# Feed-forward matmul moved to float32r with a high/low operand split, its scratch buffers, and an earlier start for the next batch's first norm

A Trainium2 kernel in Tile, reviewed for correctness before it was run.

## The reference

~~~python
import numpy as np
import jax
import jax.numpy as jnp
def _softmax(x, axis=-1):
    return jax.nn.softmax(x, axis=axis)
def _gelu(x):
    return jax.nn.gelu(x, approximate=True)
def _silu(x):
    return jax.nn.silu(x)
def _sigmoid(x):
    return jax.nn.sigmoid(x)
def _layernorm(x, axis=-1, eps=1e-05):
    m = jnp.mean(x, axis=axis, keepdims=True)
    v = jnp.var(x, axis=axis, keepdims=True)
    return (x - m) / jnp.sqrt(v + eps)
def _scatter_add(tgt, idx, src, axis=0):
    return tgt.at[idx].add(src)
def _segment_sum(src, seg, n):
    return jax.ops.segment_sum(src, seg, n)
kernel_name = 'mk_decoder_preln_d1_seqx_r2_f0b5b6'
def setup_inputs(seed: int=0):
    np.random.seed(seed)
    _w = jnp.asarray
    def _rec_inputs():
        import jax
        import jax.numpy as jnp
        _rk = jax.random.key(seed)
        x = 7.22e-05 + 1 * jax.random.normal(jax.random.fold_in(_rk, 1), (2, 2048, 512), jnp.float32)
        _lenS = 2048 - jax.random.randint(jax.random.fold_in(_rk, 7), (2,), 0, max(1, 2048 // 4) + 1, jnp.int32)
        _lenS2 = 77 - jax.random.randint(jax.random.fold_in(_rk, 8), (2,), 0, max(1, 77 // 4) + 1, jnp.int32)
        _ctx_1024P = jax.random.normal(jax.random.fold_in(_rk, 11), (2, 16, 512), jnp.float32)
        _ctx_1024c = jax.random.dirichlet(jax.random.fold_in(_rk, 511), 0.3 * jnp.ones((16,), jnp.float32), (2, 77))
        _ctx_1024t = jnp.einsum('bsk,bkd->bsd', _ctx_1024c, _ctx_1024P)
        _ctx_1024t = _ctx_1024t * jax.lax.rsqrt(jnp.mean(jnp.square(_ctx_1024t)) + 1e-12) * 0.953939
        ctx_1024 = -4.77421e-07 + 0.031248 * (_ctx_1024t + 0.3 * jax.random.normal(jax.random.fold_in(_rk, 611), (2, 77, 512), jnp.float32))
        return (x, ctx_1024)
    x, ctx_1024 = _rec_inputs()
    def _L0_attn_setup():
        import jax, jax.numpy as jnp
        import numpy as np
        B, S, D, H = (4, 1024, 512, 16)
        DK = D // H
        def apply_rope(x, pos, inv_freq):
            sincos = pos[:, :, None].astype(jnp.float32) * inv_freq
            sin = jnp.repeat(jnp.sin(sincos), 2, axis=-1)[:, None]
            cos = jnp.repeat(jnp.cos(sincos), 2, axis=-1)[:, None]
            x_rot = jnp.stack([-x[..., 1::2], x[..., ::2]], axis=-1).reshape(x.shape)
            return x * cos + x_rot * sin
        key = jax.random.key(seed)
        ks = jax.random.split(key, 5)
        scale = 1.0 / np.sqrt(D)
        x = jax.random.normal(ks[0], (B, S, D), dtype=jnp.float32)
        W_q = jax.random.normal(ks[1], (D, D), dtype=jnp.float32) * scale
        W_k = jax.random.normal(ks[2], (D, D), dtype=jnp.float32) * scale
        W_v = jax.random.normal(ks[3], (D, D), dtype=jnp.float32) * scale
        W_o = jax.random.normal(ks[4], (D, D), dtype=jnp.float32) * scale
        return {'x': x, 'W_q': W_q, 'W_k': W_k, 'W_v': W_v, 'W_o': W_o}
    _L0_attn_all = _L0_attn_setup()
    _L0_attn_in = {k: v for k, v in _L0_attn_all.items() if k in ('W_q', 'W_k', 'W_v', 'W_o')}
    del _L0_attn_all
    def _L0_xattn_setup():
        import jax, jax.numpy as jnp
        import numpy as np
        E, T, H, F = (8, 512, 512, 2048)
        key = jax.random.key(seed)
        k1, k2, k3 = jax.random.split(key, 3)
        x = jax.random.normal(k1, (E, T, H), dtype=jnp.float32)
        w1 = jax.random.normal(k2, (E, F, H), dtype=jnp.float32) * (1.0 / np.sqrt(H))
        w2 = jax.random.normal(k3, (E, F, H), dtype=jnp.float32) * (1.0 / np.sqrt(F))
        return {'x': x, 'w1': w1, 'w2': w2}
    _L0_xattn_all = _L0_xattn_setup()
    _L0_xattn_in = {k: v for k, v in _L0_xattn_all.items() if k in ()}
    del _L0_xattn_all
    def _L0_ffn_setup():
        import jax, jax.numpy as jnp
        import numpy as np
        MAX_VAL = 100.0
        key = jax.random.key(seed)
        k1, k2, k3 = jax.random.split(key, 3)
        B, S, D_IN, D_OUT = (4, 4096, 512, 512)
        x = jax.random.normal(k1, (B, S, D_IN), dtype=jnp.float32)
        weights = jax.random.normal(k2, (D_OUT, D_IN), dtype=jnp.float32)
        scale = jnp.ones((D_OUT,), dtype=jnp.float32)
        bias = jax.random.normal(k3, (D_OUT,), dtype=jnp.float32)
        return {'x': x, 'weights': weights, 'scale': scale, 'bias': bias}
    _L0_ffn_all = _L0_ffn_setup()
    _L0_ffn_in = {k: v for k, v in _L0_ffn_all.items() if k in ('weights', 'scale', 'bias')}
    del _L0_ffn_all
    return {'x': x, 'ctx_1024': ctx_1024, 'L0_attn_W_q': _L0_attn_in['W_q'], 'L0_attn_W_k': _L0_attn_in['W_k'], 'L0_attn_W_v': _L0_attn_in['W_v'], 'L0_attn_W_o': _L0_attn_in['W_o'], 'L0_ffn_weights': _L0_ffn_in['weights'], 'L0_ffn_scale': _L0_ffn_in['scale'], 'L0_ffn_bias': _L0_ffn_in['bias']}
def reference(x, ctx_1024, L0_attn_W_q, L0_attn_W_k, L0_attn_W_v, L0_attn_W_o, L0_ffn_weights, L0_ffn_scale, L0_ffn_bias):
    import jax
    import jax.numpy as jnp
    def _L0_attn_ref(x, W_q, W_k, W_v, W_o):
        import jax, jax.numpy as jnp
        import numpy as np
        B, S, D, H = (4, 1024, 512, 16)
        DK = D // H
        def apply_rope(x, pos, inv_freq):
            sincos = pos[:, :, None].astype(jnp.float32) * inv_freq
            sin = jnp.repeat(jnp.sin(sincos), 2, axis=-1)[:, None]
            cos = jnp.repeat(jnp.cos(sincos), 2, axis=-1)[:, None]
            x_rot = jnp.stack([-x[..., 1::2], x[..., ::2]], axis=-1).reshape(x.shape)
            return x * cos + x_rot * sin
        b, s, _ = x.shape
        pos = jnp.arange(s)[None, :]
        inv_freq = 1.0 / 10000.0 ** (jnp.arange(0, DK, 2, dtype=jnp.float32) / DK)
        def proj(W):
            return (x @ W.T).reshape(b, s, H, DK).transpose(0, 2, 1, 3)
        Q = apply_rope(proj(W_q), pos, inv_freq)
        K = apply_rope(proj(W_k), pos, inv_freq)
        V = proj(W_v)
        scores = jnp.einsum('bhqd,bhkd->bhqk', Q, K) / jnp.sqrt(jnp.float32(DK))
        attn = jax.nn.softmax(scores, axis=-1)
        out = jnp.einsum('bhqk,bhkd->bhqd', attn, V)
        out = out.transpose(0, 2, 1, 3).reshape(b, s, D)
        return out @ W_o.T
    def _L0_xattn_ref(x, w1, w2):
        import jax, jax.numpy as jnp
        import numpy as np
        E, T, H, F = (8, 512, 512, 2048)
        h = jnp.einsum('eth,efh->etf', x, w1)
        g = jax.nn.gelu(h, approximate=True)
        out = jnp.einsum('etf,efh->eth', g, w2)
        return out
    def _L0_ffn_ref(x, weights, scale, bias):
        import jax, jax.numpy as jnp
        import numpy as np
        MAX_VAL = 100.0
        w = (weights >= 0.0).astype(x.dtype) * 2.0 - 1.0
        y = jnp.einsum('bsi,oi->bso', x, w)
        y = y * scale + bias
        y = jnp.clip(y, -MAX_VAL, MAX_VAL)
        return y
    x = x + _L0_attn_ref(_layernorm(x, axis=-1), L0_attn_W_q, L0_attn_W_k, L0_attn_W_v, L0_attn_W_o)
    x = x + _L0_xattn_ref(_layernorm(x, axis=-1), ctx_1024, ctx_1024)
    x = x + _L0_ffn_ref(_layernorm(x, axis=-1), L0_ffn_weights, L0_ffn_scale, L0_ffn_bias)
    return x
_drawn_inputs = setup_inputs
def setup_inputs(seed=0):
    import zlib
    import numpy as np
    out = dict(_drawn_inputs(seed))
    spreads = {'L0_ffn_scale': (1.0, 0.2)}
    factors = {}
    for name, (base, spread) in spreads.items():
        noise = np.random.default_rng([zlib.crc32(name.encode()), seed]).standard_normal(out[name].shape)
        drawn = base * np.exp(spread * noise) if base else spread * noise
        out[name] = jnp.asarray(drawn.astype(out[name].dtype))
    for name, factor in factors.items():
        out[name] = (out[name] * factor).astype(out[name].dtype)
    return out
~~~

## The kernel before

This version passed the check below.

~~~python
import math
from contextlib import ExitStack
import concourse.bass as bass
import concourse.tile as tile
from concourse import mybir
from concourse.masks import make_identity
from concourse._compat import with_exitstack
F32 = mybir.dt.float32
BF16 = mybir.dt.bfloat16
AF = mybir.ActivationFunctionType
ALU = mybir.AluOpType
AX = mybir.AxisListType
P = 128
B, S, D = 2, 2048, 512
H, DK = 16, 32
C = 77
ND = D // P
BLK = 512
NB = S // BLK
CPB = BLK // P
NCH = S // P
HQ = 256
NU = NB * ND * 2
STEPS = NCH // 2
AHEAD = STEPS + 2
SCALE = 1.0 / math.sqrt(DK)
EPS = 1e-5
MAX_VAL = 100.0
GELU_C = math.sqrt(2.0 / math.pi)
@with_exitstack
def decoder_layer(
    ctx: ExitStack,
    tc: tile.TileContext,
    x: bass.AP,
    ctx_kv: bass.AP,
    ctx_t: bass.AP,
    wq_t: bass.AP,
    wk_t: bass.AP,
    wv_t: bass.AP,
    wo_t: bass.AP,
    wf_t: bass.AP,
    f_scale: bass.AP,
    f_bias: bass.AP,
    rope_cos: bass.AP,
    rope_sin: bass.AP,
    out: bass.AP,
):
    nc = tc.nc
    const = ctx.enter_context(tc.tile_pool(name="const", bufs=1))
    kvq = ctx.enter_context(tc.tile_pool(name="kvq", bufs=1))
    xpool = ctx.enter_context(tc.tile_pool(name="xpool", bufs=2))
    xlate = ctx.enter_context(tc.tile_pool(name="xlate", bufs=4))
    big = ctx.enter_context(tc.tile_pool(name="big", bufs=3))
    sums = ctx.enter_context(tc.tile_pool(name="sums", bufs=3))
    work = ctx.enter_context(tc.tile_pool(name="work", bufs=5))
    small = ctx.enter_context(tc.tile_pool(name="small", bufs=2))
    ps_t = ctx.enter_context(tc.tile_pool(name="ps_t", bufs=4, space=bass.MemoryType.PSUM))
    ps_s = ctx.enter_context(tc.tile_pool(name="ps_s", bufs=3, space=bass.MemoryType.PSUM))
    ps_acc = ctx.enter_context(tc.tile_pool(name="ps_acc", bufs=1, space=bass.MemoryType.PSUM))
    def load_x(b, ch, pool=xpool):
        t = pool.tile([P, D], F32, tag="x", name=f"x_{b}_{ch}")
        nc.sync.dma_start(t, x[b, ch * P : (ch + 1) * P, :])
        return t
    def load_w(src, name):
        t = const.tile([P, ND, D], F32, tag=name, name=name)
        nc.sync.dma_start(t, src.rearrange("(i p) o -> p i o", p=P))
        return t
    def load_qkv():
        return [load_w(w, name) for w, name in ((wk_t, "wk"), (wq_t, "wq"), (wv_t, "wv"))]
    x_next = [load_x(0, 0), load_x(0, 1)]
    qkv = load_qkv()
    cos = const.tile([P, NCH, DK // 2], F32, tag="cos", name="cos")
    sin = const.tile([P, NCH, DK // 2], F32, tag="sin", name="sin")
    nc.sync.dma_start(cos, rope_cos.rearrange("(c p) d -> p c d", p=P))
    nc.sync.dma_start(sin, rope_sin.rearrange("(c p) d -> p c d", p=P))
    ident = const.tile([P, P], F32, tag="ident", name="ident")
    make_identity(nc, ident)
    ident_b = const.tile([P, P], BF16, tag="ident_b", name="ident_b")
    nc.vector.tensor_copy(ident_b, ident)
    ones_b = const.tile([P, P], BF16, tag="ones_b", name="ones_b")
    nc.vector.memset(ones_b, 1.0)
    ones = const.tile([P, DK], F32, tag="ones", name="ones")
    nc.vector.memset(ones, 1.0)
    minus_half = const.tile([P, CPB], F32, tag="minus_half", name="minus_half")
    nc.vector.memset(minus_half, -0.5)
    mts = []
    for n in range(2):
        mt = const.tile([P, 2, 4, DK], BF16, tag=f"mt{n}", name=f"mt{n}")
        nc.vector.memset(mt, 0.0)
        mts.append(mt)
    late = {}
    def late_loads():
        late["wo"] = load_w(wo_t, "wo")
        wf = load_w(wf_t, "wf")
        nc.vector.tensor_scalar(wf, wf, 0.0, 2.0, ALU.is_ge, ALU.mult)
        nc.vector.tensor_scalar_add(wf, wf, -1.0)
        late["wf"] = wf
        for name, src in (("fs", f_scale), ("fb", f_bias)):
            t = const.tile([P, D], F32, tag=name, name=name)
            nc.sync.dma_start(t, src.to_broadcast([P, D]))
            late[name] = t
    def load_ctx(b):
        t = const.tile([C, D], F32, tag="ctx", name=f"ctx_{b}")
        nc.sync.dma_start(t, ctx_kv[b])
        tt = const.tile([P, ND, C], F32, tag="ctxT", name=f"ctxT_{b}")
        nc.sync.dma_start(tt, ctx_t[b].rearrange("(i p) c -> p i c", p=P))
        late["ctx"] = t, tt
    def chunk_stats(xc, mv):
        st = small.tile([P, 6], F32, tag="st", name="st")
        nc.vector.bn_stats(st, xc)
        nc.vector.bn_aggr(mv, st)
    def stats_tile(n, tag=""):
        return small.tile([P, n, 4], F32, tag=f"stats{n}{tag}", name="stats")
    def scale_and_shift(engine, stats):
        y, off = stats[:, :, 2], stats[:, :, 3]
        engine.tensor_scalar(y, stats[:, :, 1], EPS, None, ALU.add)
        nc.gpsimd.tensor_tensor(y, y, minus_half[:, : stats.shape[1]], ALU.pow)
        engine.tensor_mul(off, stats[:, :, 0], y)
        engine.tensor_scalar(off, off, -1.0, None, ALU.mult)
        return y, off
    def norm(ahead, b, ch):
        xc = ahead.pop(0)
        stats = stats_tile(1)
        chunk_stats(xc, stats[:, 0, 0:2])
        y, off = scale_and_shift(nc.gpsimd, stats)
        xn = work.tile([P, D], F32, tag="w", name="xn")
        nc.scalar.activation(xn, xc, AF.Identity, bias=off, scale=y)
        if ch + 2 < NCH:
            ahead.append(load_x(b, ch + 2))
        return xn
    def turn(xn):
        pt = ps_t.tile([P, ND, P], F32, tag="t", name="pt")
        for i in range(ND):
            nc.tensor.transpose(pt[:, i, :], xn[:, i * P : (i + 1) * P], ident)
        xnt = work.tile([P, ND, P], F32, tag="w", name="xnt")
        nc.scalar.copy(xnt, pt)
        return xnt
    def project_batch(b, ahead, att, xnt, wk, wq, wv):
        def times(dst, xnt, w, part=range(ND)):
            for i in part:
                nc.tensor.matmul(dst, xnt[:, i, :], w[:, i, :], start=(i == 0), stop=(i == ND - 1))
        def transpose_qk(ch, qk, which=(0, 1)):
            blk, c = divmod(ch, CPB)
            cols = slice(c * P, (c + 1) * P)
            for a in which:
                pt = ps_s.tile([P, ND, P], F32, tag="s", name="ptqk")
                for i in range(ND):
                    nc.tensor.transpose(pt[:, i, :], qk[:, a, i * P : (i + 1) * P], ident)
                (nc.vector.tensor_copy if a else nc.scalar.copy)((att.q, att.k)[a][blk][:, :, cols], pt)
            if c == CPB - 1 and 1 in which:
                att.open_block(blk)
        def values(ch, xnt, pool=None):
            pv = (pool or ps_s).tile([P, D], F32, tag="t" if pool else "s", name="pv")
            times(pv, xnt, wv)
            v = kvq.tile([P, D], F32, tag=f"v{ch}", name=f"v_{b}_{ch}")
            nc.scalar.copy(v, pv)
            att.v.append(v)
        def rotate(ch, a, ps, r):
            half = [P, H, DK // 2]
            cs = cos[:, ch, None, :, None].to_broadcast(half + [2])
            sn = sin[:, ch, None, :].to_broadcast(half)
            pairs = ps.rearrange("p (h i t) -> p h i t", i=DK // 2, t=2)
            t1 = r[:, 0, a, :].rearrange("p (h i t) -> p h i t", i=DK // 2, t=2)
            t2 = r[:, 1, a, :].rearrange("p (h i t) -> p h i t", i=DK // 2, t=2)
            nc.vector.tensor_tensor(t1, pairs, cs, ALU.mult)
            nc.vector.scalar_tensor_tensor(
                t2[:, :, :, 0], pairs[:, :, :, 1], -1.0, sn, ALU.mult, ALU.mult
            )
            nc.vector.tensor_tensor(t2[:, :, :, 1], pairs[:, :, :, 0], sn, ALU.mult)
            nc.gpsimd.tensor_add(r[:, 0, a], r[:, 0, a], r[:, 1, a])
        held = None
        for ch in range(NCH):
            if ch == (NB - 1) * CPB:
                drain()
            blk, c = divmod(ch, CPB)
            if c == 0:
                att.q.append(kvq.tile([P, ND, BLK], F32, tag=f"q{blk}", name=f"q_{b}_{blk}"))
                att.k.append(kvq.tile([P, ND, BLK], F32, tag=f"k{blk}", name=f"k_{b}_{blk}"))
            r = big.tile([P, 2, 2, D], F32, tag="s", name="r")
            xn = norm(ahead, b, ch + 1) if ch + 1 < NCH else None
            pk = ps_t.tile([P, D], F32, tag="t", name="pk")
            pq = ps_t.tile([P, D], F32, tag="t", name="pq")
            if ch == NCH - 1:
                break
            times(pk, xnt, wk)
            rotate(ch, 1, pk, r)
            att.lead(1)
            background_between(2)
            times(pq, xnt, wq)
            rotate(ch, 0, pq, r)
            background_between(2)
            if held is not None:
                transpose_qk(*held)
            held = (ch, r[:, 0])
            xnt_next = turn(xn)
            if ch < NCH - 2:
                values(ch, xnt)
            else:
                left = xnt
            att.lead(1)
            background_between(2)
            xnt = xnt_next
        times(pk, xnt, wk)
        rotate(ch, 1, pk, r)
        transpose_qk(*held)
        values(ch - 1, left, ps_t)
        transpose_qk(ch, r[:, 0], (1,))
        for i in range(ND):
            times(pq, xnt, wq, (i,))
            att.lead(1)
        rotate(ch, 0, pq, r)
        att.lead(2 * AHEAD)
        values(ch, xnt, ps_t)
        transpose_qk(ch, r[:, 0], (0,))
        att.split_maxima(0)
        att.turn_maxima(0)
        att.key_steps()
    alone = []
    def side():
        return nc.vector if alone else nc.gpsimd
    attending = []
    banks = [0]
    def bank(shape, name):
        banks[0] += 1
        if attending or (alone and banks[0] % 2):
            return ps_s.tile(shape, F32, tag="s", name=name)
        return ps_t.tile(shape, F32, tag="t", name=name)
    spare = []
    def work_tile(shape, name):
        if not alone:
            return work.tile(shape, F32, tag="w", name=name)
        if not spare:
            for n in "kqv":
                t = const.tile([P, ND, D], F32, tag=f"w{n}", name=f"spare{n}")
                spare.extend(t[:, i, :] for i in range(ND))
        t = spare.pop(0)
        spare.append(t)
        return t[: shape[0], : shape[1]]
    def after_attention(b, blk, ot, first, end):
        wo, wf, fs, fb = late["wo"], late["wf"], late["fs"], late["fb"]
        ctxn, ctxt = late["ctx"]
        n = end - first
        tag = f"c{first}" if n == 1 else ""
        chunks = [slice(c * P, (c + 1) * P) for c in range(first, end)]
        whole = slice(first * P, end * P)
        xs = [load_x(b, blk * CPB + c, xlate) for c in range(first, end)]
        yield True
        def add_to_x(matmuls, mv):
            for c in range(n):
                ps = bank([P, D], "po")
                matmuls(ps, chunks[c])
                nc.vector.tensor_add(xs[c], ps, xs[c])
                yield False
                chunk_stats(xs[c], mv[:, c, 0:2])
                yield c + 1 < n
        def norm(mv):
            y, off = scale_and_shift(side(), mv)
            yield False
            yield False
            for c in range(n):
                xn = work_tile([P, D], "xn2")
                nc.scalar.activation(
                    xn, xs[c], AF.Identity, bias=off[:, c : c + 1], scale=y[:, c : c + 1]
                )
                yield True
                pt = bank([P, ND, P], "pt2")
                for i in range(ND):
                    nc.tensor.transpose(pt[:, i, :], xn[:, i * P : (i + 1) * P], ident)
                nc.scalar.copy(ot[:, :, chunks[c]], pt)
                yield c + 1 == n
        def project_out(ps, cols):
            for i in range(ND):
                nc.tensor.matmul(ps, ot[:, i, cols], wo[:, i, :], start=(i == 0), stop=(i == ND - 1))
        mv = stats_tile(n, tag)
        yield from add_to_x(project_out, mv)
        yield from norm(mv)
        ph = bank([C, n * P], "ph")
        for i in range(ND):
            nc.tensor.matmul(ph, ctxt[:, i, :], ot[:, i, whole], start=(i == 0), stop=(i == ND - 1))
        h = work_tile([C, n * P], "h")
        nc.scalar.copy(h, ph)
        yield False
        u = work_tile([C, n * P], "u")
        side().tensor_mul(u, h, h)
        yield False
        side().tensor_scalar(u, u, 0.044715, 1.0, ALU.mult, ALU.add)
        side().tensor_mul(u, u, h)
        yield False
        yield False
        nc.scalar.activation(u, u, AF.Tanh, scale=GELU_C)
        yield False
        side().tensor_scalar(u, u, 1.0, 0.5, ALU.add, ALU.mult)
        side().tensor_mul(u, u, h)
        yield False
        yield True
        def attend_ctx(ps, cols):
            nc.tensor.matmul(ps, u[:, cols.start - whole.start : cols.stop - whole.start], ctxn, start=True, stop=True)
        mv = stats_tile(n, tag)
        yield from add_to_x(attend_ctx, mv)
        yield from norm(mv)
        for c, cols in enumerate(chunks):
            pf = bank([P, D], "pf")
            for i in range(ND):
                nc.tensor.matmul(pf, ot[:, i, cols], wf[:, i, :], start=(i == 0), stop=(i == ND - 1))
            y = work_tile([P, D], "y")
            nc.vector.tensor_mul(y, pf, fs)
            yield False
            side().tensor_add(y, y, fb)
            yield False
            side().tensor_scalar(y, y, -MAX_VAL, MAX_VAL, ALU.max, ALU.min)
            side().tensor_add(xs[c], xs[c], y)
            r0 = blk * BLK + (first + c) * P
            nc.sync.dma_start(out[b, r0 : r0 + P, :], xs[c])
            yield True
    queue = []
    tail = []
    heavy = [False]
    def background(n, light=False):
        while queue and n > 0 and not (light and heavy[0]):
            more = next(queue[0], queue)
            if more is queue:
                queue.pop(0)
                heavy[0] = False
            else:
                heavy[0] = more
                n -= 1
    def background_between(n):
        if heavy[0]:
            background(1)
            n -= 1
        background(n, light=True)
    def drain():
        while queue:
            background(1)
    class Attention:
        def __init__(self, b):
            self.b = b
            self.q, self.k, self.v = [], [], []
            self.units = [(qb, g, hf) for qb in range(NB - 1) for g in range(ND) for hf in range(2)]
            self.units += [(NB - 1, g, hf) for hf in range(2) for g in range(ND)]
            self.mx = {}
            self.mrow = {}
            self.acc = {}
            self.due = []
            self.st = {}
            self.rows = [slice(h * DK, (h + 1) * DK) for h in range(4)]
        def maxima(self, n, heads):
            u, i = divmod(n, STEPS)
            if u >= NU:
                return None
            qb, g, hf = self.units[u]
            qc, kb = divmod(i, NB)
            if u not in self.mx:
                self.mx[u] = small.tile([P, 2, 4, NB], F32, tag="mx", name="mx")
            q0 = hf * HQ + qc * P
            tiles = []
            for h in heads:
                ps = ps_s.tile([P, BLK], F32, tag="s", name="ps")
                nc.tensor.matmul(
                    ps,
                    self.q[qb][self.rows[h], g, q0 : q0 + P],
                    self.k[kb][self.rows[h], g, :],
                    start=True,
                    stop=True,
                )
                tiles.append((h, ps))
            mx = self.mx[u]
            def reduce():
                for h, ps in tiles:
                    nc.vector.tensor_reduce(mx[:, qc, h, kb : kb + 1], ps, AX.X, ALU.max)
            return reduce
        def split_maxima(self, u):
            mx = self.mx.pop(u)
            neg = small.tile([P, 2, 4], F32, tag="neg", name="neg")
            nc.vector.tensor_reduce(neg, mx, AX.X, ALU.max, negate=True)
            mt = mts[u % 2]
            nc.gpsimd.tensor_copy(mt[:, :, :, 0], neg)
            nc.gpsimd.tensor_tensor(neg, neg, mt[:, :, :, 0], ALU.subtract)
            nc.gpsimd.tensor_copy(mt[:, :, :, 1], neg)
            nc.gpsimd.tensor_tensor(neg, neg, mt[:, :, :, 1], ALU.subtract)
            nc.gpsimd.tensor_copy(mt[:, :, :, 2], neg)
        def turn_maxima(self, u):
            mt = mts[u % 2]
            mrow = small.tile([P, 2, P], BF16, tag="mrow", name="mrow")
            if u > 0:
                nc.sync.dma_start_transpose(mrow, mt.rearrange("p c h d -> p (c h d)"))
            else:
                pt = ps_s.tile([P, 2, P], BF16, tag="s", name="ptm")
                for c in range(2):
                    nc.tensor.transpose(
                        pt[:, c, :], mt[:, c].rearrange("p h d -> p (h d)"), ident_b
                    )
                nc.vector.tensor_copy(mrow, pt)
            self.mrow[u] = mrow.rearrange("p c q -> p (c q)")
        def key_steps(self):
            self.dk = [None] + [
                const.tile([P, ND, BLK], F32, tag=f"w{n}", name=f"dk{n}") for n in "kqv"
            ]
            def differences(g):
                for kb in range(1, NB):
                    nc.gpsimd.tensor_sub(
                        self.dk[kb][:, g, :], self.k[kb][:, g, :], self.k[kb - 1][:, g, :]
                    )
                    yield False
            def others():
                for g in range(1, ND):
                    for _ in differences(g):
                        for _ in range(4):
                            yield False
            for _ in differences(0):
                pass
            queue.append(others())
        @staticmethod
        def chunk(i, c):
            return (i % NB) * CPB + (i // NB) * 2 + c
        def lower(self, u, heads):
            mrow = self.mrow[u]
            for h in heads:
                r = self.rows[h]
                self.st[h] = ps_t.tile([P, 2, HQ], F32, tag="t", name="st")
                nc.tensor.matmul(
                    self.st[h],
                    ones_b[r, :],
                    mrow[r, None, :].to_broadcast([DK, 2, HQ]),
                    start=True,
                    stop=False,
                    skip_group_check=True,
                )
        def scores(self, u, i, heads, c):
            qb, g, hf = self.units[u]
            kb, kc = divmod(self.chunk(i, c), CPB)
            keys = self.dk[kb] if kb else self.k[kb]
            for h in heads:
                r = self.rows[h]
                nc.tensor.matmul(
                    self.st[h][:, c, :],
                    keys[r, g, kc * P : (kc + 1) * P],
                    self.q[qb][r, g, hf * HQ : (hf + 1) * HQ],
                    start=False,
                    stop=True,
                    skip_group_check=True,
                )
        def weigh(self, step, c):
            u, i, pw, sm = step
            qb, g, hf = self.units[u]
            if i == 0 and c == 0:
                self.acc[u] = ps_acc.tile([P, 2, HQ], F32, tag="acc", name="acc")
            acc = self.acc[u]
            for h in range(4):
                d0 = g * P + h * DK
                nc.tensor.matmul(
                    acc[self.rows[h], 0, :],
                    self.v[self.chunk(i, c)][:, d0 : d0 + DK],
                    pw[:, h, c, :],
                    start=(i == 0 and c == 0),
                    stop=(i == STEPS - 1 and c == 1),
                    skip_group_check=True,
                )
        def total(self, step, part):
            u, i, pw, sm = step
            acc = self.acc[u]
            for h in range(4):
                nc.tensor.matmul(
                    acc[self.rows[h], 1, part],
                    ones,
                    sm[:, h, part],
                    start=False,
                    stop=(i == STEPS - 1),
                    skip_group_check=True,
                )
        def divide(self, u):
            qb, g, hf = self.units[u]
            acc = self.acc.pop(u)
            num = work.tile([P, 2, HQ], F32, tag="w", name="num")
            nc.scalar.copy(num, acc)
            yield
            last = self.b == B - 1 and u == NU - 1
            for c in range(2):
                part = slice(c * P, (c + 1) * P)
                nc.vector.reciprocal(num[:, 1, part], num[:, 1, part])
                if not last:
                    yield
                (nc.vector if last else nc.gpsimd).tensor_mul(
                    self.q[qb][:, g, hf * HQ + c * P : hf * HQ + (c + 1) * P],
                    num[:, 0, part],
                    num[:, 1, part],
                )
            if g == ND - 1 and (hf == 1 or qb == NB - 1):
                first = hf * (CPB // 2) if qb == NB - 1 else 0
                late = self.b == B - 1 and qb == NB - 1
                size = 1 if late else (hf + 1) * (CPB // 2) - first
                for c in range(first, (hf + 1) * (CPB // 2), size):
                    (tail if late else queue).append(
                        after_attention(self.b, qb, self.q[qb], c, c + size)
                    )
        def open_block(self, kb):
            for n in range(AHEAD):
                if n % NB == kb:
                    self.due += [(n, (0, 1)), (n, (2, 3))]
        def lead(self, pairs):
            while self.due and pairs > 0:
                self.maxima(*self.due.pop(0))()
                pairs -= 1
        def run(self):
            prev = None
            sums_due = None
            ends = []
            def finish():
                while ends and next(ends[0], ends) is ends:
                    ends.pop(0)
            def first_half():
                if prev is not None:
                    self.weigh(prev, 0)
                if sums_due is not None:
                    self.total(sums_due, slice(0, P))
            def second_half():
                nonlocal sums_due
                if prev is not None:
                    self.weigh(prev, 1)
                if sums_due is not None:
                    self.total(sums_due, slice(P, HQ))
                sums_due = prev
                if prev is not None and prev[1] == STEPS - 1:
                    self.total(prev, slice(0, HQ))
                    ends.append(self.divide(prev[0]))
                    sums_due = None
            ordered = tc.manual_schedule(
                engines={
                    mybir.EngineType.PE,
                    mybir.EngineType.DVE,
                    mybir.EngineType.Activation,
                    mybir.EngineType.Pool,
                }
            )
            ordered.__enter__()
            attending.append(True)
            more = self.b + 1 < B
            for t in range(NU * STEPS):
                u, i = divmod(t, STEPS)
                if more and t == (NU - 1) * STEPS:
                    self.x_next = [load_x(self.b + 1, 0), load_x(self.b + 1, 1)]
                if more and t == NU * STEPS - 2:
                    xn = norm(self.x_next, self.b + 1, 0)
                pw = big.tile([P, 4, 2, HQ], F32, tag="s", name="pw")
                sm = sums.tile([P, 4, HQ], F32, tag="sm", name="sm")
                for heads, others in (((0, 1), (2, 3)), ((2, 3), (0, 1))):
                    if i % NB == 0:
                        self.lower(u, heads)
                    self.scores(u, i, heads, 0)
                    reduce = self.maxima(t + AHEAD, others)
                    self.scores(u, i, heads, 1)
                    for h in heads:
                        nc.scalar.activation(pw[:, h], self.st[h], AF.Exp, scale=SCALE)
                    hs = slice(heads[0], heads[1] + 1)
                    nc.gpsimd.tensor_add(sm[:, hs, :], pw[:, hs, 0, :], pw[:, hs, 1, :])
                    if reduce:
                        reduce()
                    if heads[0] == 0:
                        first_half()
                        finish()
                        if u >= NU - ND:
                            background(1)
                        elif t % 2 == 1:
                            background(1, light=True)
                    else:
                        finish()
                        second_half()
                        if prev is not None and prev[1] == STEPS - 1:
                            finish()
                        if (t + AHEAD) % STEPS == STEPS - 1 and u + 1 < NU:
                            self.split_maxima(u + 1)
                            self.turn_maxima(u + 1)
                        background(1)
                prev = (u, i, pw, sm)
            xnt = turn(xn) if more else None
            first_half()
            second_half()
            while ends:
                finish()
            attending.clear()
            ordered.__exit__(None, None, None)
            return xnt
    xnt = turn(norm(x_next, 0, 0))
    for b in range(B):
        att = Attention(b)
        project_batch(b, x_next, att, xnt, *qkv)
        if b == 0:
            late_loads()
        load_ctx(b)
        xnt = att.run()
        if b + 1 < B:
            x_next = att.x_next
            qkv = load_qkv()
    alone.append(True)
    queue += tail
    while queue:
        for piece in list(queue):
            if next(piece, queue) is queue:
                queue.remove(piece)
def kernel(**inputs):
    import numpy as _np
    import concourse.bacc as _bacc
    import concourse.tile as _tile
    from concourse import mybir as _mybir
    from concourse.bass_utils import run_bass_kernel_spmd as _run
    f32 = _np.float32
    inv_freq = f32(1.0) / _np.power(f32(10000.0), _np.arange(0, DK, 2, dtype=f32) / f32(DK))
    angle = _np.arange(S, dtype=f32)[:, None] * inv_freq.astype(f32)
    def flipped(name):
        a = _np.asarray(inputs[name])
        return _np.swapaxes(a, -1, -2)
    given = {
        "x": inputs["x"],
        "ctx": inputs["ctx_1024"],
        "ctx_t": flipped("ctx_1024"),
        "wq_t": flipped("L0_attn_W_q"),
        "wk_t": flipped("L0_attn_W_k"),
        "wv_t": flipped("L0_attn_W_v"),
        "wo_t": flipped("L0_attn_W_o"),
        "wf_t": flipped("L0_ffn_weights"),
        "f_scale": _np.asarray(inputs["L0_ffn_scale"]).reshape(1, D),
        "f_bias": _np.asarray(inputs["L0_ffn_bias"]).reshape(1, D),
        "rope_cos": _np.cos(angle),
        "rope_sin": _np.sin(angle),
    }
    nc = _bacc.Bacc("TRN2", target_bir_lowering=False, num_devices=1)
    arrays, args = {}, []
    for name, a in given.items():
        a = _np.ascontiguousarray(a)
        arrays[f"in_{name}_dram"] = a
        args.append(
            nc.dram_tensor(f"in_{name}_dram", a.shape, _mybir.dt.from_np(a.dtype), kind="ExternalInput").ap()
        )
    args.append(nc.dram_tensor("out_0_dram", (B, S, D), F32, kind="ExternalOutput").ap())
    with _tile.TileContext(nc) as tc:
        decoder_layer(tc, *args)
    r = _run(nc, [arrays], core_ids=[0])
    return r.results[0]["out_0_dram"]
~~~

## The change

The feed-forward weights are only ±1, so they are exact in float32r. The normalised activations are split into a rounded high part and a low remainder, and eight float32r matmuls accumulate both in one PSUM bank, replacing four float32 matmuls at nearly the same precision. The split is taken straight from the transpose's PSUM tile, so the copy back into `ot` disappears. The statistics of the next batch's first chunk are also started a few steps before its activation, to hide their latency.

~~~diff
--- before.py
+++ after.py
@@ -5,8 +5,9 @@
 from concourse import mybir
 from concourse.masks import make_identity
 from concourse._compat import with_exitstack
 F32 = mybir.dt.float32
+F32R = mybir.dt.float32r
 BF16 = mybir.dt.bfloat16
 AF = mybir.ActivationFunctionType
 ALU = mybir.AluOpType
 AX = mybir.AxisListType
@@ -90,11 +91,13 @@
         mts.append(mt)
     late = {}
     def late_loads():
         late["wo"] = load_w(wo_t, "wo")
-        wf = load_w(wf_t, "wf")
-        nc.vector.tensor_scalar(wf, wf, 0.0, 2.0, ALU.is_ge, ALU.mult)
-        nc.vector.tensor_scalar_add(wf, wf, -1.0)
+        drawn = big.tile([P, ND, D], F32, tag="s", name="wf")
+        nc.sync.dma_start(drawn, wf_t.rearrange("(i p) o -> p i o", p=P))
+        nc.vector.tensor_scalar(drawn, drawn, 0.0, 2.0, ALU.is_ge, ALU.mult)
+        wf = const.tile([P, ND, D], F32R, tag="wf", name="signs")
+        nc.vector.tensor_scalar_add(wf, drawn, -1.0)
         late["wf"] = wf
         for name, src in (("fs", f_scale), ("fb", f_bias)):
             t = const.tile([P, D], F32, tag=name, name=name)
             nc.sync.dma_start(t, src.to_broadcast([P, D]))
@@ -117,17 +120,21 @@
         nc.gpsimd.tensor_tensor(y, y, minus_half[:, : stats.shape[1]], ALU.pow)
         engine.tensor_mul(off, stats[:, :, 0], y)
         engine.tensor_scalar(off, off, -1.0, None, ALU.mult)
         return y, off
-    def norm(ahead, b, ch):
+    def chunk_norm(ahead, b, ch):
         xc = ahead.pop(0)
         stats = stats_tile(1)
         chunk_stats(xc, stats[:, 0, 0:2])
         y, off = scale_and_shift(nc.gpsimd, stats)
+        yield
         xn = work.tile([P, D], F32, tag="w", name="xn")
         nc.scalar.activation(xn, xc, AF.Identity, bias=off, scale=y)
         if ch + 2 < NCH:
             ahead.append(load_x(b, ch + 2))
+        yield xn
+    def norm(ahead, b, ch):
+        *_, xn = chunk_norm(ahead, b, ch)
         return xn
     def turn(xn):
         pt = ps_t.tile([P, ND, P], F32, tag="t", name="pt")
         for i in range(ND):
@@ -224,18 +231,18 @@
         banks[0] += 1
         if attending or (alone and banks[0] % 2):
             return ps_s.tile(shape, F32, tag="s", name=name)
         return ps_t.tile(shape, F32, tag="t", name=name)
-    spare = []
-    def work_tile(shape, name):
+    spare = {F32: [], F32R: []}
+    def work_tile(shape, name, kind=F32):
         if not alone:
-            return work.tile(shape, F32, tag="w", name=name)
-        if not spare:
-            for n in "kqv":
-                t = const.tile([P, ND, D], F32, tag=f"w{n}", name=f"spare{n}")
-                spare.extend(t[:, i, :] for i in range(ND))
-        t = spare.pop(0)
-        spare.append(t)
+            return work.tile(shape, kind, tag="w", name=name)
+        if not spare[kind]:
+            for n in "kq" if kind == F32 else "v":
+                t = const.tile([P, ND, D], kind, tag=f"w{n}", name=f"spare{n}")
+                spare[kind].extend(t[:, i, :] for i in range(ND))
+        t = spare[kind].pop(0)
+        spare[kind].append(t)
         return t[: shape[0], : shape[1]]
     def after_attention(b, blk, ot, first, end):
         wo, wf, fs, fb = late["wo"], late["wf"], late["fs"], late["fb"]
         ctxn, ctxt = late["ctx"]
@@ -252,9 +259,9 @@
                 nc.vector.tensor_add(xs[c], ps, xs[c])
                 yield False
                 chunk_stats(xs[c], mv[:, c, 0:2])
                 yield c + 1 < n
-        def norm(mv):
+        def norm(mv, take):
             y, off = scale_and_shift(side(), mv)
             yield False
             yield False
             for c in range(n):
@@ -265,16 +272,44 @@
                 yield True
                 pt = bank([P, ND, P], "pt2")
                 for i in range(ND):
                     nc.tensor.transpose(pt[:, i, :], xn[:, i * P : (i + 1) * P], ident)
-                nc.scalar.copy(ot[:, :, chunks[c]], pt)
-                yield c + 1 == n
+                yield from take(c, pt)
+        def keep(c, pt):
+            nc.scalar.copy(ot[:, :, chunks[c]], pt)
+            yield c + 1 == n
+        def feed_forward(c, pt):
+            parts = [work_tile([P, D], name, F32R) for name in ("high", "low")]
+            parts = [part.rearrange("p (i t) -> p i t", t=P) for part in parts]
+            nc.scalar.copy(parts[0], pt)
+            nc.vector.tensor_sub(parts[1], pt, parts[0])
+            yield True
+            pf = bank([P, D], "pf")
+            for k, part in enumerate(parts):
+                for i in range(ND):
+                    nc.tensor.matmul(
+                        pf,
+                        part[:, i, :],
+                        wf[:, i, :],
+                        start=(k == 0 and i == 0),
+                        stop=(k == 1 and i == ND - 1),
+                    )
+            y = work_tile([P, D], "y")
+            nc.vector.tensor_mul(y, pf, fs)
+            yield False
+            side().tensor_add(y, y, fb)
+            yield False
+            side().tensor_scalar(y, y, -MAX_VAL, MAX_VAL, ALU.max, ALU.min)
+            side().tensor_add(xs[c], xs[c], y)
+            r0 = blk * BLK + (first + c) * P
+            nc.sync.dma_start(out[b, r0 : r0 + P, :], xs[c])
+            yield False
         def project_out(ps, cols):
             for i in range(ND):
                 nc.tensor.matmul(ps, ot[:, i, cols], wo[:, i, :], start=(i == 0), stop=(i == ND - 1))
         mv = stats_tile(n, tag)
         yield from add_to_x(project_out, mv)
-        yield from norm(mv)
+        yield from norm(mv, keep)
         ph = bank([C, n * P], "ph")
         for i in range(ND):
             nc.tensor.matmul(ph, ctxt[:, i, :], ot[:, i, whole], start=(i == 0), stop=(i == ND - 1))
         h = work_tile([C, n * P], "h")
@@ -296,23 +331,9 @@
         def attend_ctx(ps, cols):
             nc.tensor.matmul(ps, u[:, cols.start - whole.start : cols.stop - whole.start], ctxn, start=True, stop=True)
         mv = stats_tile(n, tag)
         yield from add_to_x(attend_ctx, mv)
-        yield from norm(mv)
-        for c, cols in enumerate(chunks):
-            pf = bank([P, D], "pf")
-            for i in range(ND):
-                nc.tensor.matmul(pf, ot[:, i, cols], wf[:, i, :], start=(i == 0), stop=(i == ND - 1))
-            y = work_tile([P, D], "y")
-            nc.vector.tensor_mul(y, pf, fs)
-            yield False
-            side().tensor_add(y, y, fb)
-            yield False
-            side().tensor_scalar(y, y, -MAX_VAL, MAX_VAL, ALU.max, ALU.min)
-            side().tensor_add(xs[c], xs[c], y)
-            r0 = blk * BLK + (first + c) * P
-            nc.sync.dma_start(out[b, r0 : r0 + P, :], xs[c])
-            yield True
+        yield from norm(mv, feed_forward)
     queue = []
     tail = []
     heavy = [False]
     def background(n, light=False):
@@ -538,10 +559,13 @@
             for t in range(NU * STEPS):
                 u, i = divmod(t, STEPS)
                 if more and t == (NU - 1) * STEPS:
                     self.x_next = [load_x(self.b + 1, 0), load_x(self.b + 1, 1)]
+                if more and t == NU * STEPS - STEPS // 2:
+                    next_norm = chunk_norm(self.x_next, self.b + 1, 0)
+                    next(next_norm)
                 if more and t == NU * STEPS - 2:
-                    xn = norm(self.x_next, self.b + 1, 0)
+                    xn = next(next_norm)
                 pw = big.tile([P, 4, 2, HQ], F32, tag="s", name="pw")
                 sm = sums.tile([P, 4, HQ], F32, tag="sm", name="sm")
                 for heads, others in (((0, 1), (2, 3)), ((2, 3), (0, 1))):
                     if i % NB == 0:
~~~

## The check

The check is the build for the chip, then a run in the instruction-level simulator with its race detector on. The run must end, and the outputs must be finite and agree with the reference within bounds. The ways it can end:

A. it passes
B. a data race: two accesses to the same memory (SBUF, PSUM or DRAM) that nothing orders, a PSUM bank conflict among them
C. a semaphore race: a wait that different increments can meet, or an increment or clear that is not ordered with a wait and can change what the wait sees
D. deadlock or hang: instructions wait on each other for ever, whether the build finds the cycle, the simulator stops, or the run times out
E. NaN or inf turns up in an output or on the way
F. wrong values: finite, but they differ from the reference by more than the check allows
G. a read of memory that was never written or still holds another tile's data, or an access out of bounds
H. the build refuses the kernel: no space, an operand or instruction that the hardware rules do not allow, or a check of the builder such as low-precision accumulation
I. the chip stops the program with an error

## The review, before the run

**Sign weights.** `drawn` takes a `big` slot (4·512 fp32, the same 8 KiB as `r` and `pw`). A DMA fills it as F32, and `tensor_scalar_add(wf, drawn, -1.0)` writes the F32R tile. No DMA casts, and the last writer of `wf` produces float32r. Its SBUF cost is unchanged. Safe.

**Split numerics.** `high` is the rounded copy, `low` is `pt - high`, and the weights are ±1. Two passes recover nearly full precision whichever way float32r rounds. `tensor_sub` has one PSUM input and one SBUF input, within the Trainium skill's PSUM page limit of one PSUM tensor input per Vector instruction. Safe.

**PSUM.** `pt` is written, copied and subtracted inside one piece. `pf` is opened, accumulated (`start` at k=0,i=0, `stop` at k=1,i=3) and read by `tensor_mul` inside one piece. The output is 512 fp32, one bank. No background bank stays live across a yield. During attention the two maxima tiles are reduced before any background piece asks `ps_s` for a slot. Safe.

**`work` slots (5) while not alone.** The feed-forward holds two tiles (`high`, `low`) across a yield, no more than `h` and `u` did. With `xnt`, `xn` and the next `xnt` from `turn` in `project_batch` the peak is at most 5. Safe.

**`chunk_norm`.** The first `next` runs at t = NU·8−4 and the second at NU·8−2. `stats1` has two slots and no other user in between. `*_, xn = ...` exhausts the generator and takes the last yield. Safe.

**Piece counts.** The old tail gave 2+3 yields per chunk and the new one gives 1+4. For n=4 the total stays at 56 pieces. Each query block's 64 attention steps run at least 64 pieces, so the queue is empty when the last tail starts.

**Scratch in the tail (least trust).** When `alone` is set, `work_tile` hands out slices round-robin and never waits for a consumer. Correctness rests only on having more slices than live values.

The last block of batch 1 puts four generators in `tail`, one per chunk (`size = 1 if late`). The final loop advances each by one piece per round. All have n=1 and none has started, so they move in lockstep.

- F32 comes from `"kq"`: 8 slices. Allocation goes `xn2` 0–3, `h` 4–7, `u` 0–3, second `xn2` 4–7, `y` 0–3. Each earlier holder is dead at reuse. This just fits.
- F32R comes from `"v"`: one tile, 4 slices. In one round each of the four generators allocates `high` and `low`, fills them, then stops at `yield True`. That is 8 live values in 4 slices.

The sequence is `t = spare[kind].pop(0)` followed by `spare[kind].append(t)`:

- chunk 0 gets slices 0,1
- chunk 1 gets slices 2,3
- chunk 2 gets slices 0,1 again
- chunk 3 gets slices 2,3 again

Only in the next round does chunk 0 issue `nc.tensor.matmul(pf, part[:, i, :], ...)`. Its `parts` then hold chunk 2's activations, and chunk 1 reads chunk 3's.

All of this is inside one tile, and Tile orders conflicting accesses in the order traced. The overwrite is therefore a properly ordered write followed by a read. No race, stale slot, unwritten read or deadlock is reported.

The result is that rows 1536–1791 of batch 1 receive the feed-forward output of rows 1792–2047, added to their own residual. The matmul sums 512 normalised values with random signs, so its standard deviation is near 22 before scale and bias. The swapped rows are wrong by tens. 256 of 4096 rows are affected, far beyond rounding.

**Residual build risk.** A float32r operand rule or a mixed-dtype tag could be refused. However, both operands are float32r, K=M=128, N=512, all start at partition 0, and mixed dtypes in one tag already occur (`ptm` is BF16 in `ps_s` tag `s`).

Chances: A 3%, B 1%, C 1%, D 2%, E 1%, F 85%, G 2%, H 4%, I 1%.

Forecast: F.

## The result

The version gave wrong values.

~~~text
output 0 (2, 2048, 512): relative error 3.497e-01 (under 2e-2 is asked for); farthest at (1, 1591, 445): -96.12774658203125 for 91.80733489990234
~~~

## The repair

A later version passed the same check. Against the failing version:

~~~diff
--- before.py
+++ after.py
@@ -237,9 +237,11 @@
         if not alone:
             return work.tile(shape, kind, tag="w", name=name)
         if not spare[kind]:
-            for n in "kq" if kind == F32 else "v":
-                t = const.tile([P, ND, D], kind, tag=f"w{n}", name=f"spare{n}")
-                spare[kind].extend(t[:, i, :] for i in range(ND))
+            if kind == F32:
+                tiles = [const.tile([P, ND, D], F32, tag=f"w{n}", name=f"spare{n}") for n in "kqv"]
+            else:
+                tiles = [big.tile([P, ND, D], F32R, tag="s", name="parts") for _ in range(2)]
+            spare[kind].extend(t[:, i, :] for t in tiles for i in range(ND))
         t = spare[kind].pop(0)
         spare[kind].append(t)
         return t[: shape[0], : shape[1]]
~~~

## Why

**The fault.** The scratch for the `high` and `low` parts is too small for the four generators that run together at the end.

Once `alone` is set, `work_tile` hands out slices in a ring with `t = spare[kind].pop(0)` and `spare[kind].append(t)`. It never asks whether a slice's reader has been issued. For F32R the ring is filled by `for n in "kq" if kind == F32 else "v":`, so it holds one tile of ND = 4 slices.

**The demand.** The last query block of batch 1 goes to `tail` with `size = 1 if late`. That makes four generators of one chunk each: two appended for `hf` = 0 and two for `hf` = 1. The final loop, `for piece in list(queue):`, calls `next` on each once per round, so equal generators stay in step.

In one round each of the four runs `parts = [work_tile([P, D], name, F32R) for name in ("high", "low")]`, fills both parts and stops at `yield True`. The matmuls come in the next round. Eight values are live in four slices:

| generator | slices |
|---|---|
| chunk 0 | 0, 1 |
| chunk 1 | 2, 3 |
| chunk 2 | 0, 1 |
| chunk 3 | 2, 3 |

**The outcome.** In the next round chunk 0 multiplies chunk 2's parts and chunk 1 multiplies chunk 3's. Chunks 2 and 3 read their own. Rows 1536–1791 of batch 1 therefore get the feed-forward result of rows 1792–2047, added to their own residual.

All slices are views of one live tile. To Tile each reuse is a write followed by a read, correctly ordered. No race, released slot or unwritten byte exists, so only the values show the fault.

**The message.** The farthest element is row 1591 of batch 1, which is 1536 + 55, inside chunk 0. If the relative error is a ratio of norms (its definition is not shown), it can be predicted. One row in 16 carries the difference of two nearly independent outputs, so the ratio is about √(2/16) = 0.354. Residual, bias and any positive correlation between rows would lower it a little. The tool printed 0.3497.

**The repair.** The deciding line is `tiles = [big.tile([P, ND, D], F32R, tag="s", name="parts") for _ in range(2)]`. Two tiles give eight slices, two per generator. Each generator calls `feed_forward` once because n = 1, so no F32R slice is handed out twice. This cures the fault and does not silence the check, though no slice is left over.

The tiles take two of the three `big` slots under tag `s`. Each is 4·512 fp32, as large as `pw` and `r`, and neither of those is allocated any more at that point.

Giving F32 the tiles `"kqv"` restores the earlier pool of 12 slices. By count it was not needed: with eight, `xn2` takes 0–3, `h` 4–7, `u` 0–3, the second `xn2` 4–7 and `y` 0–3, each after the earlier holder's last read. Only the whole repair was run, so this rests on counting.

**Not settled.** Only one bad element is printed, so the full set of wrong rows is derived from the code. The passing repair leaves `feed_forward`, the float32r sign weights and `chunk_norm` as they were, which clears them of this failure.

## On a chip

Yes: the program itself writes chunk 2's and chunk 3's parts over those of chunks 0 and 1 before issuing the matmuls that read them, and the dependencies enforce that order, so a chip would also produce finite wrong rows. This rests on the code; no run on a chip is shown.

## The review in hindsight

The review was right in cause and letter. The deciding step was to count live values against slices under the final loop's real interleaving: "That is 8 live values in 4 slices." It took the number of generators from `size = 1 if late`, the lockstep from the `for piece in list(queue)` loop, and the hold across a yield from the `yield True` before the matmuls.

It then asked why no other check would fire, and answered that all slices belong to one tile, so the overwrite is properly ordered. That separated F from B and G. Its predicted rows, 1536–1791 of batch 1, contain the printed worst row 1591, and its "wrong by tens" fits a worst difference of about 188.

One loose word: "The swapped rows" suggests an exchange, but by its own slice table chunks 2 and 3 keep their own results. Nothing in the forecast depended on it. The phrase "more slices than live values" is loose too: the repaired ring passes with eight slices for eight values, and in a ring the order of hand-outs counts as well.

## What to carry to other kernels

When a kernel recycles slices of one tile through its own list, Tile sees only ordered accesses to that tile, so a race or slot check does not catch a slice reused too early. For each such ring, count the values live at once: the number of interleaved generators times the values each holds across a yield. A round-robin ring hands out its oldest slice even when others are free, so check also that the hand-outs between a value's own and its last read are fewer than the slices. Recount when a change splits the pool by dtype or adds a value held across a yield. Here one ring became two, and the F32R ring got four slices for eight live values.
